# Early-region bias split: ScalarE adds the constant to the upper 64 partitions, TensorE and VectorE handle only the lower 64, with retimed catch-up steps

A Trainium2 kernel in raw Bass, reviewed for correctness before it was run.

## The reference

~~~python
import numpy as np
import jax
import jax.numpy as jnp
def _softmax(x, axis=-1):
    return jax.nn.softmax(x, axis=axis)
def _gelu(x):
    return jax.nn.gelu(x, approximate=True)
def _silu(x):
    return jax.nn.silu(x)
def _sigmoid(x):
    return jax.nn.sigmoid(x)
def _layernorm(x, axis=-1, eps=1e-05):
    m = jnp.mean(x, axis=axis, keepdims=True)
    v = jnp.var(x, axis=axis, keepdims=True)
    return (x - m) / jnp.sqrt(v + eps)
def _scatter_add(tgt, idx, src, axis=0):
    return tgt.at[idx].add(src)
def _segment_sum(src, seg, n):
    return jax.ops.segment_sum(src, seg, n)
kernel_name = 'mk_conv_seq_d2_conv_nchw16_r2_356d16'
def setup_inputs(seed: int=0):
    np.random.seed(seed)
    _w = jnp.asarray
    def _rec_inputs():
        import jax
        import jax.numpy as jnp
        _gk = jax.random.key(seed)
        x = -7.109e-05 + 0.9999 * jax.random.normal(jax.random.fold_in(_gk, 1), (1, 16, 1024, 1024), jnp.float32)
        return x
    x = _rec_inputs()
    def _L0_conv_setup():
        import jax, jax.numpy as jnp
        import numpy as np
        EPS = 1e-06
        key = jax.random.key(seed)
        k0, k1, k2 = jax.random.split(key, 3)
        B, H, S, MW = (1, 16, 1024, 32)
        x = jax.random.normal(k0, (B, H, S, S), dtype=jnp.float32)
        W1 = jax.random.normal(k1, (1, MW), dtype=jnp.float32)
        b1 = jnp.zeros((MW,), dtype=jnp.float32)
        W2 = jax.random.normal(k2, (MW, H), dtype=jnp.float32) * (1.0 / np.sqrt(MW))
        b2 = jnp.zeros((H,), dtype=jnp.float32)
        c = jnp.float32(0.1)
        L_multiplier = jnp.float32(1.0)
        init_L = jnp.float32(512.0)
        return {'x': x, 'W1': W1, 'b1': b1, 'W2': W2, 'b2': b2, 'c': c, 'L_multiplier': L_multiplier, 'init_L': init_L}
    _L0_conv_all = _L0_conv_setup()
    _L0_conv_in = {k: v for k, v in _L0_conv_all.items() if k in ('W1', 'b1', 'W2', 'b2', 'c', 'L_multiplier', 'init_L')}
    del _L0_conv_all
    def _L1_conv_setup():
        import jax, jax.numpy as jnp
        import numpy as np
        B, N, T, S = (1, 16, 1024, 1024)
        G, I = (1, 2)
        M = N // G
        key = jax.random.key(seed)
        ks = jax.random.split(key, 8)
        return {'inputs': jax.random.normal(ks[0], (B, N, T, S), dtype=jnp.float32), 'qw1': jax.random.normal(ks[1], (B, T, G, I, M), dtype=jnp.float32) * 0.05, 'qw2': jax.random.normal(ks[2], (B, T, G, I, M), dtype=jnp.float32) * 0.05, 'kw1': jax.random.normal(ks[3], (B, S, G, I, M), dtype=jnp.float32) * 0.05, 'kw2': jax.random.normal(ks[4], (B, S, G, I, M), dtype=jnp.float32) * 0.05, 'qdd': jax.random.normal(ks[5], (B, T, G, M), dtype=jnp.float32) * 0.05, 'kdd': jax.random.normal(ks[6], (B, S, G, M), dtype=jnp.float32) * 0.05, 'w': jax.random.normal(ks[7], (G, M, M), dtype=jnp.float32) * 0.02}
    _L1_conv_all = _L1_conv_setup()
    _L1_conv_in = {k: v for k, v in _L1_conv_all.items() if k in ('qw1', 'qw2', 'kw1', 'kw2', 'qdd', 'kdd', 'w')}
    del _L1_conv_all
    return {'x': x, 'L0_conv_W1': _L0_conv_in['W1'], 'L0_conv_b1': _L0_conv_in['b1'], 'L0_conv_W2': _L0_conv_in['W2'], 'L0_conv_b2': _L0_conv_in['b2'], 'L0_conv_c': _L0_conv_in['c'], 'L0_conv_L_multiplier': _L0_conv_in['L_multiplier'], 'L0_conv_init_L': _L0_conv_in['init_L'], 'L1_conv_qw1': _L1_conv_in['qw1'], 'L1_conv_qw2': _L1_conv_in['qw2'], 'L1_conv_kw1': _L1_conv_in['kw1'], 'L1_conv_kw2': _L1_conv_in['kw2'], 'L1_conv_qdd': _L1_conv_in['qdd'], 'L1_conv_kdd': _L1_conv_in['kdd'], 'L1_conv_w': _L1_conv_in['w']}
def reference(x, L0_conv_W1, L0_conv_b1, L0_conv_W2, L0_conv_b2, L0_conv_c, L0_conv_L_multiplier, L0_conv_init_L, L1_conv_qw1, L1_conv_qw2, L1_conv_kw1, L1_conv_kw2, L1_conv_qdd, L1_conv_kdd, L1_conv_w):
    import jax
    import jax.numpy as jnp
    def _L0_conv_ref(x, W1, b1, W2, b2, c, L_multiplier, init_L):
        import jax, jax.numpy as jnp
        import numpy as np
        EPS = 1e-06
        S = x.shape[-1]
        idx = jnp.arange(S)
        rel = jnp.tril(idx[:, None] - idx[None, :]).astype(jnp.float32)
        threshold = jnp.abs(L_multiplier * init_L)
        pos = jnp.maximum(rel.max(axis=-1), threshold)[:, None]
        nd = jnp.log(jnp.abs(c * rel) + 1.0) / (jnp.log(jnp.abs(c * pos) + 1.0) + EPS)
        nd = nd.astype(x.dtype)
        h = jax.nn.relu(nd[..., None] * W1[0] + b1)
        bias = jnp.einsum('qkm,mh->qkh', h, W2) + b2
        return x + bias.transpose(2, 0, 1)[None]
    def _L1_conv_ref(inputs, qw1, qw2, kw1, kw2, qdd, kdd, w):
        import jax, jax.numpy as jnp
        import numpy as np
        B, N, T, S = (1, 16, 1024, 1024)
        G, I = (1, 2)
        M = N // G
        b, n, t, s = inputs.shape
        g, m = (w.shape[0], w.shape[1])
        x = inputs.reshape(b, g, m, t, s)
        wi = w + jnp.eye(m, dtype=w.dtype)
        ret = jnp.einsum('BGMTS,GMN->BGNTS', x, wi)
        hq = jnp.einsum('BGMTS,BTGIM->BGITS', x, qw1)
        ret = ret + jnp.einsum('BGITS,BTGIM->BGMTS', hq, qw2)
        hk = jnp.einsum('BGMTS,BSGIM->BGITS', x, kw1)
        ret = ret + jnp.einsum('BGITS,BSGIM->BGMTS', hk, kw2)
        ret = ret + jnp.einsum('BGMTS,BTGM->BGMTS', x, qdd)
        ret = ret + jnp.einsum('BGMTS,BSGM->BGMTS', x, kdd)
        return ret.reshape(b, n, t, s)
    def _gn(v, G=8, eps=1e-05):
        B_, C_, H_, W_ = v.shape
        g = v.reshape(B_, G, C_ // G, H_, W_)
        m = jnp.mean(g, axis=(2, 3, 4), keepdims=True)
        s = jnp.var(g, axis=(2, 3, 4), keepdims=True)
        return ((g - m) / jnp.sqrt(s + eps)).reshape(v.shape)
    def _ln_c(v, eps=1e-06):
        m = jnp.mean(v, axis=1, keepdims=True)
        s = jnp.var(v, axis=1, keepdims=True)
        return (v - m) / jnp.sqrt(s + eps)
    def _ln_t(v, eps=1e-05):
        m = jnp.mean(v, axis=-1, keepdims=True)
        s = jnp.var(v, axis=-1, keepdims=True)
        return (v - m) / jnp.sqrt(s + eps)
    def _to_tokens(v):
        B_, C_, H_, W_ = v.shape
        return v.reshape(B_, C_, H_ * W_).transpose(0, 2, 1)
    def _from_tokens(t, like):
        B_, C_, H_, W_ = like.shape
        return t.transpose(0, 2, 1).reshape(B_, C_, H_, W_)
    x = _L0_conv_ref(x, L0_conv_W1, L0_conv_b1, L0_conv_W2, L0_conv_b2, L0_conv_c, L0_conv_L_multiplier, L0_conv_init_L)
    x = _L1_conv_ref(x, L1_conv_qw1, L1_conv_qw2, L1_conv_kw1, L1_conv_kw2, L1_conv_qdd, L1_conv_kdd, L1_conv_w)
    return x
_drawn_inputs = setup_inputs
def setup_inputs(seed=0):
    import zlib
    import numpy as np
    out = dict(_drawn_inputs(seed))
    spreads = {'L0_conv_b1': (0.0, 0.1), 'L0_conv_b2': (0.0, 0.1)}
    factors = {'L1_conv_qw1': 4.033, 'L1_conv_qw2': 4.011, 'L1_conv_kw1': 3.98, 'L1_conv_kw2': 3.996}
    for name, (base, spread) in spreads.items():
        noise = np.random.default_rng([zlib.crc32(name.encode()), seed]).standard_normal(out[name].shape)
        drawn = base * np.exp(spread * noise) if base else spread * noise
        out[name] = jnp.asarray(drawn.astype(out[name].dtype))
    for name, factor in factors.items():
        out[name] = (out[name] * factor).astype(out[name].dtype)
    return out
~~~

## The kernel before

This version passed the check below.

~~~python
import concourse.bass as bass
from concourse import mybir
F32 = mybir.dt.float32
ALU = mybir.AluOpType
ACT = mybir.ActivationFunctionType
P = 128
H = 16
S = 1024
BLOCKS = P // H
W = S // BLOCKS
REGIONS = S // W
HID = 32
SLOTS = P // HID
ROWS = 8
COLS = ROWS * W
BANK = 512
CHUNK = 32
CHUNKS = W // CHUNK
LAG = CHUNK // ROWS
CATCH_UP = (8, 10, 12, 15)
RING = 4
PAIRS = CHUNK // (2 * ROWS)
TILES = W // ROWS
HALF = REGIONS // 2
SETUP_TILES = 2
TABLE = S + W - 1
DMA = 16
PER_CHUNK = BLOCKS * DMA
EPS = 1e-6
def build(nc, x, W1, b1, W2, b2, c, L_mult, init_L, qw1, qw2, kw1, kw2, qdd, kdd, w, out):
    a_mats = nc.dram_tensor("a_mats", (REGIONS, CHUNKS, H, H * CHUNK), F32, kind="Internal").ap()
    b_mats = nc.dram_tensor("b_mats", (BLOCKS, CHUNKS, H, H * CHUNK), F32, kind="Internal").ap()
    from contextlib import ExitStack
    with ExitStack() as ctx:
        def sb(name, shape):
            return ctx.enter_context(nc.sbuf_tensor(name, shape, F32))
        def sem(name):
            return ctx.enter_context(nc.semaphore(name))
        y = sb("y", [P, W, W])
        mixed = sb("mixed", [P, W, W])
        mats = sb("mats", [P, 2, P, CHUNK])
        x_last = sb("x_last", [P, CHUNK, W])
        hidden = sb("hidden", [P, RING, COLS])
        log_table = sb("log_table", [P, TABLE])
        row_scale = sb("row_scale", [P, S])
        w2_blocks = sb("w2_blocks", [P, 2, P])
        ident = sb("ident", [P, P])
        w1_col = sb("w1_col", [P, 1])
        b1_col = sb("b1_col", [P, 1])
        b2_col = sb("b2_col", [P, 2])
        relu_b1 = sb("relu_b1", [P, 1])
        zero_col = sb("zero_col", [P, 1])
        slot_col = sb("slot_col", [P, 1])
        c_col = sb("c_col", [P, 1])
        thr_col = sb("thr_col", [P, 3])
        a_inputs = sb("a_inputs", [P, 896])
        spare_b = mixed[:].rearrange("p t s -> p (t s)")
        spare_a = x_last[:].rearrange("p t s -> p (t s)")
        comp = {"a": spare_a[:, 0:2048], "b": spare_b[:, 0:2048]}
        term = {"a": spare_a[:, 2048:4096], "b": spare_b[:, 2048:4096]}
        turned = {"a": term["a"], "b": spare_b[:, 4096:6144]}
        first = {"a": a_inputs[:, 0:256], "b": spare_b[:, 6144:6400]}
        second = {"a": a_inputs[:, 256:512], "b": spare_b[:, 6400:6656]}
        diag = {"a": a_inputs[:, 512:640], "b": spare_b[:, 6656:6784]}
        w_eye = a_inputs[:, 640:896]
        main = ctx.enter_context(nc.psum_tensor("main", [P, 2, COLS], F32))
        bias = ctx.enter_context(nc.psum_tensor("bias", [P, 2, COLS], F32))
        weights_in = {"a": sem("weights_in_a"), "b": sem("weights_in_b")}
        consts_in = sem("consts_in")
        w2_in = sem("w2_in")
        w1_in = sem("w1_in")
        b2_in = sem("b2_in")
        zeroed = sem("zeroed")
        mats_zeroed = sem("mats_zeroed")
        indices_made = sem("indices_made")
        ident_made = sem("ident_made")
        dve_step = sem("dve_step")
        logs_wanted = sem("logs_wanted")
        logs_made = sem("logs_made")
        tables_made = sem("tables_made")
        comp_made = sem("comp_made")
        a_transposed = sem("a_transposed")
        a_turned = sem("a_turned")
        b_mats_out = sem("b_mats_out")
        a_mats_out = sem("a_mats_out")
        relu_b1_made = sem("relu_b1_made")
        const_bias_made = sem("const_bias_made")
        const_bias_read = sem("const_bias_read")
        x_in = [sem(f"x_in{i}") for i in range(CHUNKS)]
        mats_in = [sem(f"mats_in{i}") for i in range(2)]
        nd_ready = sem("nd_ready")
        nd_dve_ready = sem("nd_dve_ready")
        hidden_ready = sem("hidden_ready")
        hidden_used = sem("hidden_used")
        y_ready = sem("y_ready")
        main_ready = sem("main_ready")
        main_taken = sem("main_taken")
        out_done = sem("out_done")
        def region_tiles(k, T):
            return k * TILES + T
        def hidden_index(k, T, g, groups):
            if groups == 1:
                return k * TILES + T
            return (k - HALF) * (2 * TILES) + (HALF * TILES + g) + T * 2
        def hidden_slot(p, half, g, groups):
            return p * 2 + half if groups == 1 else 2 * half + g
        def nd_by_dve(T_half, g, groups):
            return groups == 2 and T_half == 1 and g == 1
        def nd_index(k, pair_of_tiles, T_half, g, groups):
            if groups == 1:
                return k * TILES + pair_of_tiles * 2 + T_half
            if nd_by_dve(T_half, g, groups):
                return (k - HALF) * (TILES // 2) + pair_of_tiles
            return (k - HALF) * (3 * TILES // 2) + pair_of_tiles * 3 + (HALF * TILES + 2 * T_half + g)
        def make_nd(eng, dst, t0, g):
            logs = log_table[:, bass.ds(t0 - SLOTS * W * g, ROWS)]
            scales = row_scale[:, bass.ds(t0, ROWS)]
            return eng.tensor_tensor(dst.rearrange("p (j s) -> p j s", j=ROWS),
                                     bass.AP(logs.tensor, logs.offset, [list(logs.ap[0]), [1, ROWS], [1, W]]),
                                     bass.AP(scales.tensor, scales.offset, [list(scales.ap[0]), [1, ROWS], [0, W]]),
                                     ALU.mult)
        def b_tile(k, T):
            return k * (2 * TILES) + (SETUP_TILES + T)
        def a_tile(k, T):
            return k * (2 * TILES) + (SETUP_TILES + TILES + T)
        def b_chunk(k, cc):
            return k * (2 * CHUNKS) + cc
        def a_chunk(k, cc):
            return k * (2 * CHUNKS) + (CHUNKS + cc)
        def tiles_before(chunk):
            return chunk * (2 * PAIRS) + SETUP_TILES
        def ring_use(chunk_of, k, cc):
            return k * CHUNKS + (chunk_of(0, cc) // 2 + 1)
        def wait(eng, semaphore, count):
            if not (isinstance(count, int) and count <= 0):
                eng.wait_ge(semaphore, count)
        def each_pair(eng, body, unrolled=False):
            if unrolled:
                for p in range(PAIRS):
                    body(p)
            else:
                with eng.Fori(0, PAIRS) as p:
                    body(p)
        def stages(eng, stage):
            stage(0, mix_a=False, groups=1)
            with eng.Fori(1, HALF) as k:
                stage(k, mix_a=True, groups=1)
            with eng.Fori(HALF, REGIONS) as k:
                stage(k, mix_a=True, groups=2)
            stage(REGIONS, mix_a=True, groups=0)
        def stage_steps(mix_a, groups):
            if not mix_a:
                return [(None, [T]) for T in range(TILES)]
            if not groups:
                return [(T, []) for T in range(TILES)]
            steps, done = [], 0
            for T in range(TILES):
                upto = T - LAG if T < TILES - len(CATCH_UP) else CATCH_UP[T - TILES + len(CATCH_UP)]
                steps.append((T, list(range(done, upto + 1))))
                done = max(done, upto + 1)
            return steps
        def rows(tile, first_row, n):
            return tile[:, bass.ds(first_row, n), :].rearrange("p t s -> p (t s)")
        def slot_of(ring, slot):
            return ring[:, bass.ds(slot, 1), :].rearrange("p o c -> p (o c)")
        block = ctx.enter_context(nc.Block())
        @block.sync
        def _(sp):
            def load_compact(part, v1, v2, vd):
                for dst, src in ((first[part], v1), (second[part], v2)):
                    sp.dma_start(dst.rearrange("p (b i) -> p b i", b=BLOCKS),
                                 src.rearrange("o (b p) g i m -> p (o b) (g i m)", p=P)).then_inc(weights_in[part], DMA)
                sp.dma_start(diag[part].rearrange("p (b m) -> p b m", b=BLOCKS),
                             vd.rearrange("o (b p) g m -> p (o b) (g m)", p=P)).then_inc(weights_in[part], DMA)
            def load_biases():
                for q in range(SLOTS):
                    part = slice(HID * q, HID * (q + 1))
                    sp.dma_start(w1_col[part, :], W1.rearrange("o m -> m o")).then_inc(w1_in, DMA)
                    sp.dma_start(b1_col[part, :], b1.rearrange("(m o) -> m o", o=1)).then_inc(w1_in, DMA)
            sp.dma_start(c_col[:], c.partition_broadcast(P)).then_inc(consts_in, DMA)
            sp.dma_start(thr_col[:, 0:1], L_mult.partition_broadcast(P)).then_inc(consts_in, DMA)
            sp.dma_start(thr_col[:, 1:2], init_L.partition_broadcast(P)).then_inc(consts_in, DMA)
            load_compact("b", kw1, kw2, kdd)
            load_biases()
            def load_x(k, cc):
                into = x_last[:] if cc == CHUNKS - 1 else y[:, cc * CHUNK:(cc + 1) * CHUNK, :]
                for b in range(BLOCKS):
                    sp.dma_start(into[H * b:H * (b + 1)],
                                 x[0, :, bass.ds(k * W + cc * CHUNK, CHUNK), b * W:(b + 1) * W]).then_inc(x_in[cc], DMA)
            def store(k, cc):
                sp.wait_ge(main_taken, tiles_before(a_chunk(k, cc) + 1))
                for b in range(BLOCKS):
                    sp.dma_start(out[0, :, bass.ds(k * W + cc * CHUNK, CHUNK), b * W:(b + 1) * W],
                                 mixed[H * b:H * (b + 1), cc * CHUNK:(cc + 1) * CHUNK, :]).then_inc(out_done, DMA)
            def load_mats(chunk_of, k, cc):
                wait(sp, main_ready, tiles_before(chunk_of(k, cc) - 1))
                slot = cc % 2
                for b in range(BLOCKS):
                    dst = mats[H * b:H * (b + 1), slot, H * b:H * (b + 1), :].rearrange("p n e -> p (n e)")
                    if chunk_of is b_chunk:
                        src = b_mats[b, cc]
                    else:
                        src = a_mats[bass.ds(k, 1), cc].rearrange("o m f -> (o m) f")
                    sp.dma_start(dst, src).then_inc(mats_in[slot], DMA)
            def save_mats(part, mat, taken, done):
                for half in range(2):
                    sp.wait_ge(taken, half + 1)
                    src = turned[part][:, half * COLS:(half + 1) * COLS].rearrange("p (j e) -> p j e", e=CHUNK)
                    dst = mat[:, :, half * (H // 2):(half + 1) * (H // 2), :].rearrange(
                        "b j m (n e) -> (m n) (b j) e", e=CHUNK)
                    sp.dma_start(dst, src).then_inc(done, DMA)
            def stage(k, mix_a, groups):
                if mix_a:
                    if groups:
                        sp.wait_ge(y_ready, region_tiles(k, 0))
                        load_x(k, CHUNKS - 1)
                    load_mats(a_chunk, k - 1, 0)
                    load_mats(a_chunk, k - 1, 1)
                else:
                    load_x(k, 0)
                    sp.wait_ge(zeroed, 2)
                    for q in range(SLOTS):
                        sp.dma_start(bass.AP(w2_blocks, HID * q * 2 * P + H * q, [[2 * P, HID], [P + P // 2, 2], [1, H]]),
                                     bass.AP(W2.tensor, W2.offset, [[H, HID], [0, 2], [1, H]])).then_inc(w2_in, DMA)
                    load_compact("a", qw1, qw2, qdd)
                    sp.dma_start(w_eye, w.rearrange("g m n -> g (m n)").partition_broadcast(P))\
                        .then_inc(weights_in["a"], DMA)
                    for b in range(BLOCKS):
                        sp.dma_start(b2_col[H * b:H * (b + 1), 0:1], b2.rearrange("(h o) -> h o", o=1)).then_inc(b2_in, DMA)
                    for cc in range(1, CHUNKS):
                        load_x(k, cc)
                    save_mats("b", b_mats, main_taken, b_mats_out)
                    sp.wait_ge(b_mats_out, 2 * DMA)
                    sp.wait_ge(mats_zeroed, 2)
                for cc in range(CHUNKS):
                    if mix_a:
                        if groups and cc < CHUNKS - 1:
                            sp.wait_ge(main_ready, tiles_before(a_chunk(k - 1, cc) + 1))
                            load_x(k, cc)
                        if cc + 2 < CHUNKS:
                            load_mats(a_chunk, k - 1, cc + 2)
                        elif groups:
                            load_mats(b_chunk, k, cc + 2 - CHUNKS)
                        store(k - 1, cc)
                    elif cc < 2:
                        load_mats(b_chunk, k, cc)
                if groups:
                    load_mats(b_chunk, k, 2)
                    if not mix_a:
                        save_mats("a", a_mats, a_turned, a_mats_out)
                    load_mats(b_chunk, k, 3)
                if not mix_a:
                    sp.wait_ge(a_mats_out, 2 * DMA)
            stages(sp, stage)
            sp.wait_ge(out_done, REGIONS * CHUNKS * PER_CHUNK)
        @block.gpsimd
        def _(pool):
            nc.gpsimd.iota(log_table[:], pattern=[[1, TABLE]], base=-(W - 1), channel_multiplier=0,
                           allow_small_or_imprecise_dtypes=True).then_inc(indices_made, 1)
            pool.wait_ge(indices_made, 1)
            for q in range(SLOTS):
                nc.gpsimd.iota(slot_col[HID * q:HID * (q + 1), :], pattern=[[1, 1]], base=W * q,
                               channel_multiplier=0, allow_small_or_imprecise_dtypes=True).then_inc(indices_made, 1)
            pool.wait_ge(indices_made, SLOTS + 1)
            nc.gpsimd.memset(ident[:], 0.0).then_inc(ident_made, 1)
            pool.wait_ge(ident_made, 1)
            nc.gpsimd.affine_select(out=ident[:], in_=ident[:], compare_op=ALU.not_equal, fill=1.0, base=0,
                                    pattern=[[-1, P]], channel_multiplier=1).then_inc(ident_made, 1)
            pool.wait_ge(ident_made, 2)
            pool.wait_ge(tables_made, 1)
            pool.wait_ge(logs_made, 2)
            def stage(k, mix_a, groups):
                if not groups:
                    return
                for cc in range(CHUNKS):
                    def pair(p):
                        for half in range(2):
                            T = p * 2 + (2 * PAIRS * cc + half)
                            for g in range(groups):
                                if nd_by_dve(half, g, groups):
                                    continue
                                wait(pool, hidden_used, hidden_index(k, T, g, groups) - (RING - 1))
                                make_nd(pool, slot_of(hidden, hidden_slot(p, half, g, groups)), k * W + T * ROWS, g)\
                                    .then_inc(nd_ready, 1)
                    each_pair(pool, pair, unrolled=(not mix_a and cc == 0))
            stages(pool, stage)
        @block.scalar
        def _(act):
            def zero_mats(slot):
                part = mats[:, slot].rearrange("p n e -> p (n e)")
                nc.scalar.activation(part, zero_col[:].to_broadcast([P, P * CHUNK]), ACT.Copy).then_inc(mats_zeroed, 1)
            act.wait_ge(zeroed, 1)
            zero_mats(0)
            act.wait_ge(logs_wanted, 1)
            nc.scalar.activation(row_scale[:], row_scale[:], ACT.Ln, bias=1.0, scale=c_col[:, 0:1]).then_inc(logs_made, 1)
            act.wait_ge(logs_wanted, 2)
            nc.scalar.activation(log_table[:], log_table[:], ACT.Ln, bias=1.0, scale=c_col[:, 0:1]).then_inc(logs_made, 1)
            act.wait_ge(w1_in, 2 * SLOTS * DMA)
            nc.scalar.activation(relu_b1[:], b1_col[:], ACT.Relu).then_inc(relu_b1_made, 1)
            zero_mats(1)
            def stage(k, mix_a, groups):
                if not groups:
                    return
                for cc in range(CHUNKS):
                    def pair(p):
                        for half in range(2):
                            T = p * 2 + (2 * PAIRS * cc + half)
                            for g in range(groups):
                                made = nd_index(k, p + PAIRS * cc, half, g, groups)
                                act.wait_ge(nd_dve_ready if nd_by_dve(half, g, groups) else nd_ready, made + 1)
                                tile = slot_of(hidden, hidden_slot(p, half, g, groups))
                                nc.scalar.activation(tile, tile, ACT.Relu, bias=b1_col[:, 0:1],
                                                     scale=w1_col[:, 0:1]).then_inc(hidden_ready, 1)
                    each_pair(act, pair, unrolled=(not mix_a and cc == 0))
                    if not mix_a and cc == 0:
                        for half in range(2):
                            act.wait_ge(main_ready, half + 1)
                            nc.scalar.activation(turned["b"][:, half * COLS:(half + 1) * COLS], slot_of(main, half),
                                                 ACT.Copy).then_inc(main_taken, 1)
                if mix_a:
                    act.wait_ge(out_done, k * (CHUNKS * PER_CHUNK))
                else:
                    act.wait_ge(b_mats_out, 2 * DMA)
                with act.Fori(0, TILES // 2) as p:
                    for half in range(2):
                        T = p * 2 + half
                        act.wait_ge(main_ready, b_tile(k, T) + 1)
                        nc.scalar.activation(mixed[:, :, bass.ds(T * ROWS, ROWS)],
                                             slot_of(main, half).rearrange("p (s t) -> p t s", s=ROWS),
                                             ACT.Copy).then_inc(main_taken, 1)
            stages(act, stage)
        @block.vector
        def _(dve):
            steps = [0]
            def step(instruction):
                steps[0] += 1
                instruction.then_inc(dve_step, 1)
                dve.wait_ge(dve_step, steps[0])
            def absolute(ap):
                return dve.scalar_tensor_tensor(out=ap, in0=ap, scalar=-1.0, in1=ap, op0=ALU.mult, op1=ALU.max)
            dve.memset(zero_col[:], 0.0).then_inc(zeroed, 1)
            dve.memset(w2_blocks[:], 0.0).then_inc(zeroed, 1)
            dve.wait_ge(consts_in, 3 * DMA)
            step(absolute(c_col[:]))
            step(dve.tensor_tensor(thr_col[:, 2:3], thr_col[:, 0:1], thr_col[:, 1:2], ALU.mult))
            step(absolute(thr_col[:, 2:3]))
            dve.wait_ge(indices_made, SLOTS + 1)
            step(dve.tensor_scalar(row_scale[:], log_table[:, W - 1:], thr_col[:, 2:3], None, ALU.max))
            dve.sem_inc(logs_wanted, 1)
            dve.tensor_scalar(log_table[:], log_table[:], slot_col[:, 0:1], 0.0, ALU.subtract, ALU.max)\
               .then_inc(logs_wanted, 1)
            def square(ap):
                return ap.rearrange("p (b m n) -> p b m n", b=BLOCKS, m=H)
            def rank_one(part, i, dst):
                shape = [P, BLOCKS, H, H]
                u = first[part].rearrange("p (b i m) -> p b i m", b=BLOCKS, i=2)[:, :, i, :]
                v = second[part].rearrange("p (b i m) -> p b i m", b=BLOCKS, i=2)[:, :, i, :]
                return dve.tensor_tensor(square(dst), u.unsqueeze(3).to_broadcast(shape),
                                         v.unsqueeze(2).to_broadcast(shape), ALU.mult)
            def diagonal(ap, blocks):
                return bass.AP(ap.tensor, ap.offset, [list(ap.ap[0]), [H * H, blocks], [H + 1, H]])
            def compact(part):
                dve.wait_ge(weights_in[part], DMA * (3 + (part == "a")))
                if part == "a":
                    eye = diagonal(w_eye, 1)
                    step(dve.tensor_scalar(eye, eye, 1.0, None, ALU.add))
                rank_one(part, 0, comp[part])
                step(rank_one(part, 1, term[part]))
                step(dve.tensor_tensor(comp[part], comp[part], term[part], ALU.add))
                if part == "a":
                    whole = comp[part].rearrange("p (b f) -> p b f", b=BLOCKS)
                    step(dve.tensor_tensor(whole, whole, w_eye.unsqueeze(1).to_broadcast([P, BLOCKS, H * H]), ALU.add))
                on = diagonal(comp[part], BLOCKS)
                dve.tensor_tensor(on, on, diag[part].rearrange("p (b m) -> p b m", b=BLOCKS), ALU.add)\
                   .then_inc(comp_made, 1)
            dve.wait_ge(logs_made, 1)
            step(dve.tensor_scalar(row_scale[:], row_scale[:], EPS, None, ALU.add))
            dve.reciprocal(row_scale[:], row_scale[:]).then_inc(tables_made, 1)
            compact("b")
            dve.wait_ge(b2_in, BLOCKS * DMA)
            step(dve.tensor_copy(b2_col[:, 1:2], b2_col[:, 0:1]))
            dve.wait_ge(const_bias_made, 1)
            dve.tensor_tensor(b2_col[P // 2:, 1:2], b2_col[P // 2:, 0:1], bias[P // 2:, 1, 0:1], ALU.add)\
               .then_inc(const_bias_read, 1)
            dve.wait_ge(const_bias_read, 1)
            def finish_tile(k, T, half):
                dve.wait_ge(main_taken, b_tile(k, TILES - 1) + 1)
                dve.wait_ge(main_ready, a_tile(k, T) + 1)
                dve.tensor_tensor(rows(mixed, T * ROWS, ROWS), slot_of(main, half), rows(mixed, T * ROWS, ROWS),
                                  ALU.add).then_inc(main_taken, 1)
            def add_bias(k, cc, T, half, groups):
                dve.wait_ge(x_in[cc], k * PER_CHUNK + PER_CHUNK)
                dve.wait_ge(hidden_used, hidden_index(k, T, groups - 1, groups) + 1)
                falling = bass.AP(bias, half * COLS + W - 1, [[2 * COLS, P], [W, ROWS], [-1, W]])
                y_rows = y[:, bass.ds(T * ROWS, ROWS), :]
                x_rows = x_last[:, bass.ds(T * ROWS - cc * CHUNK, ROWS), :] if cc == CHUNKS - 1 else y_rows
                dve.scalar_tensor_tensor(out=y_rows, in0=falling, scalar=b2_col[:, 2 - groups:3 - groups], in1=x_rows,
                                         op0=ALU.add, op1=ALU.add).then_inc(y_ready, 1)
            def stage(k, mix_a, groups):
                for a, biases in stage_steps(mix_a, groups):
                    for T in biases:
                        if groups == 2 and T % 2 == 0:
                            n = hidden_index(k, T + 1, 1, groups)
                            dve.wait_ge(hidden_used, n - (RING - 1))
                            make_nd(dve, hidden[:, 3, :], k * W + (T + 1) * ROWS, 1).then_inc(nd_dve_ready, 1)
                    if a is not None:
                        finish_tile(k - 1, a, a % 2)
                    for T in biases:
                        add_bias(k, T // (2 * PAIRS), T, T % 2, groups)
                if not mix_a:
                    compact("a")
                    for half in range(2):
                        dve.wait_ge(a_transposed, half + 1)
                        dve.tensor_copy(turned["a"][:, half * COLS:(half + 1) * COLS], slot_of(bias, half))\
                           .then_inc(a_turned, 1)
            stages(dve, stage)
        @block.tensor
        def _(pe):
            def transposes(part, psum, ready):
                pe.wait_ge(comp_made, 1 + (part == "a"))
                for half in range(2):
                    for b in range(BLOCKS):
                        at = (2 * b + half) * P
                        mm = pe.transpose(psum[:, half, b * P:(b + 1) * P], comp[part][:, at:at + P], ident[:])
                    mm.then_inc(ready, 1)
            pe.wait_ge(ident_made, 2)
            transposes("b", main, main_ready)
            pe.wait_ge(w2_in, SLOTS * DMA)
            pe.wait_ge(relu_b1_made, 1)
            for g in range(2):
                mm = pe.matmul(bias[:, 1, 0:1], w2_blocks[:, g, :], relu_b1[:, 0:1], start=(g == 0), stop=(g == 1))
            mm.then_inc(const_bias_made, 1)
            pe.wait_ge(const_bias_read, 1)
            def a_rows(k, cc, T, half, first_row):
                pe.wait_ge(main_taken, a_tile(k, T) - 1)
                for j in range(ROWS):
                    mm = pe.matmul(main[:, half, j * W:(j + 1) * W],
                                   mats[:, cc % 2, :, first_row + j], y[:, T * ROWS + j, :], start=True, stop=True)
                mm.then_inc(main_ready, 1)
            def bias_tile(k, T, groups):
                half, p = T % 2, T % (2 * PAIRS) // 2
                wait(pe, y_ready, region_tiles(k, T) - 1)
                pe.wait_ge(hidden_ready, hidden_index(k, T, groups - 1, groups) + 1)
                for at in range(0, COLS, BANK):
                    for g in range(groups):
                        part = slice(0, P) if groups == 1 else slice(P // 2 * g, P // 2 * (g + 1))
                        mm = pe.matmul(bias[part, half, at:at + BANK], w2_blocks[:, g, part],
                                       hidden[:, hidden_slot(p, half, g, groups), at:at + BANK],
                                       start=True, stop=True)
                        if at == COLS - BANK:
                            mm.then_inc(hidden_used, 1)
            def stage(k, mix_a, groups):
                for a, biases in stage_steps(mix_a, groups):
                    if a is not None:
                        cc = a // (2 * PAIRS)
                        if a % (2 * PAIRS) == 0:
                            pe.wait_ge(mats_in[cc % 2], ring_use(a_chunk, k - 1, cc) * PER_CHUNK)
                        a_rows(k - 1, cc, a, a % 2, a * ROWS - cc * CHUNK)
                    for T in biases:
                        bias_tile(k, T, groups)
                if not groups:
                    return
                pe.wait_ge(y_ready, region_tiles(k, TILES))
                for cc in range(CHUNKS):
                    pe.wait_ge(mats_in[cc % 2], ring_use(b_chunk, k, cc) * PER_CHUNK)
                    def columns(p):
                        for half in range(2):
                            T = p * 2 + (2 * PAIRS * cc + half)
                            pe.wait_ge(main_taken, b_tile(k, T) - 1)
                            for j in range(ROWS):
                                at = p * (2 * ROWS) + (half * ROWS + j)
                                mm = pe.matmul(main[:, half, j * W:(j + 1) * W], mats[:, cc % 2, :, at],
                                               y[:, :, cc * CHUNK + at],
                                               start=True, stop=True)
                            mm.then_inc(main_ready, 1)
                    each_pair(pe, columns, unrolled=True)
                    if not mix_a and cc == 1:
                        transposes("a", bias, a_transposed)
            stages(pe, stage)
_INS = ["x", "L0_conv_W1", "L0_conv_b1", "L0_conv_W2", "L0_conv_b2", "L0_conv_c", "L0_conv_L_multiplier",
        "L0_conv_init_L", "L1_conv_qw1", "L1_conv_qw2", "L1_conv_kw1", "L1_conv_kw2", "L1_conv_qdd", "L1_conv_kdd",
        "L1_conv_w"]
def kernel(**inputs):
    import numpy as np
    import concourse.bacc as bacc
    from concourse.bass_utils import run_bass_kernel_spmd
    nc = bacc.Bacc("TRN2", target_bir_lowering=False, num_devices=1)
    arrays, args = {}, []
    for name in _INS:
        a = np.ascontiguousarray(inputs[name])
        if a.ndim < 2 and a.size == 1:
            a = a.reshape(1, 1)
        arrays[f"in_{name}"] = a
        args.append(nc.dram_tensor(f"in_{name}", a.shape, mybir.dt.from_np(a.dtype), kind="ExternalInput").ap())
    result = nc.dram_tensor("out_mixed", (1, H, S, S), F32, kind="ExternalOutput").ap()
    build(nc, *args, result)
    r = run_bass_kernel_spmd(nc, [arrays], core_ids=[0])
    return r.results[0]["out_mixed"]
~~~

## The change

In regions 0 to 3 every key column of blocks 4 to 7 lies above the diagonal, so the position bias there is one constant per head. The change lets ScalarE add that constant to the upper 64 partitions, one 32-row chunk at a time, and counts the chunks in `y_const_ready`. TensorE puts the two 512-column halves of the remaining bias tile on different partition halves, and VectorE adds them to the lower 64 partitions with two half-length instructions. The last four bias tiles of a stage move behind the row mixing.

~~~diff
--- before.py
+++ after.py
@@ -16,9 +16,9 @@
 BANK = 512
 CHUNK = 32
 CHUNKS = W // CHUNK
 LAG = CHUNK // ROWS
-CATCH_UP = (8, 10, 12, 15)
+CATCH_UP = (8, 9, 10, 11)
 RING = 4
 PAIRS = CHUNK // (2 * ROWS)
 TILES = W // ROWS
 HALF = REGIONS // 2
@@ -92,8 +92,9 @@
         nd_dve_ready = sem("nd_dve_ready")
         hidden_ready = sem("hidden_ready")
         hidden_used = sem("hidden_used")
         y_ready = sem("y_ready")
+        y_const_ready = sem("y_const_ready")
         main_ready = sem("main_ready")
         main_taken = sem("main_taken")
         out_done = sem("out_done")
         def region_tiles(k, T):
@@ -157,9 +158,11 @@
             for T in range(TILES):
                 upto = T - LAG if T < TILES - len(CATCH_UP) else CATCH_UP[T - TILES + len(CATCH_UP)]
                 steps.append((T, list(range(done, upto + 1))))
                 done = max(done, upto + 1)
+            steps += [(None, [T]) for T in range(done, TILES)]
             return steps
+        low_half, high_half = slice(0, P // 2), slice(P // 2, P)
         def rows(tile, first_row, n):
             return tile[:, bass.ds(first_row, n), :].rearrange("p t s -> p (t s)")
         def slot_of(ring, slot):
             return ring[:, bass.ds(slot, 1), :].rearrange("p o c -> p (o c)")
@@ -211,8 +214,9 @@
                     sp.dma_start(dst, src).then_inc(done, DMA)
             def stage(k, mix_a, groups):
                 if mix_a:
                     if groups:
+                        sp.wait_ge(y_const_ready, k * CHUNKS if groups == 1 else HALF * CHUNKS)
                         sp.wait_ge(y_ready, region_tiles(k, 0))
                         load_x(k, CHUNKS - 1)
                     load_mats(a_chunk, k - 1, 0)
                     load_mats(a_chunk, k - 1, 1)
@@ -316,8 +320,17 @@
                         for half in range(2):
                             act.wait_ge(main_ready, half + 1)
                             nc.scalar.activation(turned["b"][:, half * COLS:(half + 1) * COLS], slot_of(main, half),
                                                  ACT.Copy).then_inc(main_taken, 1)
+                        act.wait_ge(const_bias_read, 1)
+                    if groups == 1:
+                        act.wait_ge(x_in[cc], k * PER_CHUNK + PER_CHUNK)
+                        if mix_a:
+                            act.wait_ge(main_ready, tiles_before(a_chunk(k - 1, cc) + 1))
+                        chunk = y[high_half, cc * CHUNK:(cc + 1) * CHUNK, :]
+                        x_chunk = x_last[high_half] if cc == CHUNKS - 1 else chunk
+                        nc.scalar.activation(chunk, x_chunk, ACT.Identity, bias=b2_col[high_half, 1:2])\
+                            .then_inc(y_const_ready, 1)
                 if mix_a:
                     act.wait_ge(out_done, k * (CHUNKS * PER_CHUNK))
                 else:
                     act.wait_ge(b_mats_out, 2 * DMA)
@@ -387,16 +400,27 @@
                 dve.wait_ge(main_taken, b_tile(k, TILES - 1) + 1)
                 dve.wait_ge(main_ready, a_tile(k, T) + 1)
                 dve.tensor_tensor(rows(mixed, T * ROWS, ROWS), slot_of(main, half), rows(mixed, T * ROWS, ROWS),
                                   ALU.add).then_inc(main_taken, 1)
+            def falling(half, first_col, first_partition, partitions, n_rows):
+                return bass.AP(bias, first_partition * 2 * COLS + half * COLS + first_col + W - 1,
+                               [[2 * COLS, partitions], [W, n_rows], [-1, W]])
             def add_bias(k, cc, T, half, groups):
                 dve.wait_ge(x_in[cc], k * PER_CHUNK + PER_CHUNK)
                 dve.wait_ge(hidden_used, hidden_index(k, T, groups - 1, groups) + 1)
-                falling = bass.AP(bias, half * COLS + W - 1, [[2 * COLS, P], [W, ROWS], [-1, W]])
-                y_rows = y[:, bass.ds(T * ROWS, ROWS), :]
-                x_rows = x_last[:, bass.ds(T * ROWS - cc * CHUNK, ROWS), :] if cc == CHUNKS - 1 else y_rows
-                dve.scalar_tensor_tensor(out=y_rows, in0=falling, scalar=b2_col[:, 2 - groups:3 - groups], in1=x_rows,
-                                         op0=ALU.add, op1=ALU.add).then_inc(y_ready, 1)
+                x_of, first = (x_last, T * ROWS - cc * CHUNK) if cc == CHUNKS - 1 else (y, T * ROWS)
+                if groups == 2:
+                    dve.scalar_tensor_tensor(out=y[:, T * ROWS:(T + 1) * ROWS, :], in0=falling(half, 0, 0, P, ROWS),
+                                             scalar=b2_col[:, 0:1], in1=x_of[:, first:first + ROWS, :],
+                                             op0=ALU.add, op1=ALU.add).then_inc(y_ready, 1)
+                    return
+                for n in range(2):
+                    top = n * (ROWS // 2)
+                    add = dve.scalar_tensor_tensor(
+                        out=y[low_half, T * ROWS + top:T * ROWS + top + ROWS // 2, :],
+                        in0=falling(half, n * BANK, n * (P // 2), P // 2, ROWS // 2), scalar=b2_col[low_half, 0:1],
+                        in1=x_of[low_half, first + top:first + top + ROWS // 2, :], op0=ALU.add, op1=ALU.add)
+                add.then_inc(y_ready, 1)
             def stage(k, mix_a, groups):
                 for a, biases in stage_steps(mix_a, groups):
                     for T in biases:
                         if groups == 2 and T % 2 == 0:
@@ -442,10 +466,10 @@
                 wait(pe, y_ready, region_tiles(k, T) - 1)
                 pe.wait_ge(hidden_ready, hidden_index(k, T, groups - 1, groups) + 1)
                 for at in range(0, COLS, BANK):
                     for g in range(groups):
-                        part = slice(0, P) if groups == 1 else slice(P // 2 * g, P // 2 * (g + 1))
-                        mm = pe.matmul(bias[part, half, at:at + BANK], w2_blocks[:, g, part],
+                        into = low_half if (g if groups == 2 else at // BANK) == 0 else high_half
+                        mm = pe.matmul(bias[into, half, at:at + BANK], w2_blocks[:, g, P // 2 * g:P // 2 * (g + 1)],
                                        hidden[:, hidden_slot(p, half, g, groups), at:at + BANK],
                                        start=True, stop=True)
                         if at == COLS - BANK:
                             mm.then_inc(hidden_used, 1)
@@ -460,8 +484,10 @@
                         bias_tile(k, T, groups)
                 if not groups:
                     return
                 pe.wait_ge(y_ready, region_tiles(k, TILES))
+                if groups == 1:
+                    pe.wait_ge(y_const_ready, k * CHUNKS + CHUNKS)
                 for cc in range(CHUNKS):
                     pe.wait_ge(mats_in[cc % 2], ring_use(b_chunk, k, cc) * PER_CHUNK)
                     def columns(p):
                         for half in range(2):
~~~

## The check

The check is the build for the chip, then a run in the instruction-level simulator with its race detector on. The run must end, and the outputs must be finite and agree with the reference within bounds. The ways it can end:

A. it passes
B. a data race: two accesses to the same memory (SBUF, PSUM or DRAM) that nothing orders, a PSUM bank conflict among them
C. a semaphore race: a wait that different increments can meet, or an increment or clear that is not ordered with a wait and can change what the wait sees
D. deadlock or hang: instructions wait on each other for ever, whether the build finds the cycle, the simulator stops, or the run times out
E. NaN or inf turns up in an output or on the way
F. wrong values: finite, but they differ from the reference by more than the check allows
G. a read of memory that was never written or still holds another tile's data, or an access out of bounds
H. the build refuses the kernel: no space, an operand or instruction that the hardware rules do not allow, or a check of the builder such as low-precision accumulation
I. the chip stops the program with an error

## The review, before the run

**Least trusted place: `x_last` in stage 0.** This buffer has two lives. It holds x rows 96 to 127 of a region, and through `spare_a` it is also `comp["a"]` (elements 0:2048) and `term["a"]` (2048:4096) on all 128 partitions.

Before the change, the stage-0 readers of the x rows were VectorE's own `add_bias` calls. VectorE's own `dve_step` wait in `compact("a")` then protected the write of `comp["a"]` that follows them. Now ScalarE reads `x_last[high_half]` as well, in `nc.scalar.activation(chunk, x_chunk, ACT.Identity, ...)` at cc = 3.

What VectorE waits for before `rank_one("a", 0, comp["a"])`:
- `x_in[3]` >= 128, which is the load and not ScalarE's read.
- `hidden_used` >= 16. Through `hidden_ready`, this proves only that ScalarE's ReLU of tile 15 is done. The Identity comes after that ReLU in ScalarE's stream.
- `weights_in["a"]` >= 64, which is DMA only, and then `dve_step`, which is VectorE's own.

None of these follows the Identity. `y_const_ready` is awaited by SP (`k * CHUNKS`, stages 1 and later) and by PE (`k * CHUNKS + CHUNKS`, before the columns), never by VectorE. PE's wait orders the later transposes and `turned["a"]`, but not the rank-one writes.

The overlap is also plausible in time. The Identity covers 4096 elements per partition, about 3.6 µs. Two fp32 bias matmuls and two 512-element adds take roughly 3 µs before `compact("a")` starts. It is an unordered write after read on partitions 64 to 127.

**Checked and found safe**
- `x_last` in later stages: SP waits for `y_const_ready` (4k, or 16 from region 4 on) before `load_x(k, CHUNKS - 1)`. The counts match four increments per stage over k = 0 to 3.
- `y[high_half]`: ScalarE waits for `x_in[cc]`. With `mix_a` it also waits for `main_ready` at `tiles_before(a_chunk(k - 1, cc) + 1)`; for cc = 3 this is 32k+2 = `a_tile(k-1,15)+1`. PE reads the columns only after `y_const_ready` 4k+4.
- ScalarE and VectorE write disjoint partitions of `y`.
- `b2_col[high_half, 1:2]`: `act.wait_ge(const_bias_read, 1)` orders it after VectorE's write.
- Steps: T = 4 to 15 carry biases 0 to 11, then `(None, [12])` to `(None, [15])`. Every bias tile occurs once, and both consumers test `a is not None`.
- Deadlock: at the end of chunk cc, ScalarE waits for row tiles up to 4cc+3. PE needs only biases up to 4cc-2 before the last of them, and their ReLUs are already issued. The ring of four admits tiles 4cc to 4cc+3 once biases up to 4cc-1 are used. No cycle appears.
- VectorE's `make_nd` for T+1 needs bias T-1 used, and its own preceding `add_bias` has already waited for that.
- Bias PSUM: columns 0:512 go to partitions 0 to 63 and columns 512:1024 to 64 to 127. `falling(half, n * BANK, n * (P // 2), ...)` reads exactly those, so the unwritten quarters are never read. Banks alternate by `half`, and the `y_ready` wait still protects tile T-2.
- `hidden_used` rises once per tile on the last matmul; `y_ready` rises on the second add, in engine order.
- Operand rules: the Trainium skill's "VectorE: DVE Perf Modes" says the back end compares the start partitions of SBUF inputs. Here `in1` and the scalar both start at 0, and the input starting at 64 is in PSUM. A small chance of refusal remains.
- Numerics: relative distance 0 gives relu(b1)·W2 + b2, which is what column 1 of `b2_col` holds. The lower half uses plain b2, as before.

Chances: A 6%, B 85%, C 1%, D 2%, E 0.5%, F 2%, G 0.5%, H 2.5%, I 0.5%.

Forecast: B

## The result

The version failed with a data race.

~~~text
RaceCondition: Single-core race (core 0)
WRITE(x_last) without proper synchronization with prior op READ(x_last) which is Activation instruction #27, but this WRITE is only synchronized with Activation instructions through #26.
Prior Instruction I-2100 : ACT Activation wait:S[x_in3]>=128 out=[dt.float32@y_set+1060864:[[16384, 64], [1, 4096]]] in=[dt.float32@x_last_set+262144:[[4096, 64], [1, 4096]], dt.float32@b2_col_set+129:[[2, 64], [1, 1]], 1, 0] func=ActivationFunctionType.Identity  update:S[y_const_ready]++1
Current Instruction I-2677 : DVE TensorTensor wait:S[dve_step]>=9 out=[dt.float32@x_last_set:[[4096, 128], [1, 2048]]] in=[dt.float32@a_inputs_set:[[896, 128], [32, 8], [1, 16], [0, 16]], dt.float32@a_inputs_set+256:[[896, 128], [32, 8], [0, 16], [1, 16]]] op=AluOpType.mult 
~~~

## The repair

A later version passed the same check. Against the failing version:

~~~diff
--- before.py
+++ after.py
@@ -17,7 +17,7 @@
 CHUNK = 32
 CHUNKS = W // CHUNK
 LAG = CHUNK // ROWS
-CATCH_UP = (8, 9, 10, 11)
+CATCH_UP = (8, 10, 12, 15)
 RING = 4
 PAIRS = CHUNK // (2 * ROWS)
 TILES = W // ROWS
@@ -215,8 +215,7 @@
             def stage(k, mix_a, groups):
                 if mix_a:
                     if groups:
-                        sp.wait_ge(y_const_ready, k * CHUNKS if groups == 1 else HALF * CHUNKS)
-                        sp.wait_ge(y_ready, region_tiles(k, 0))
+                        sp.wait_ge(main_ready, b_tile(k - 1, 0) + 1)
                         load_x(k, CHUNKS - 1)
                     load_mats(a_chunk, k - 1, 0)
                     load_mats(a_chunk, k - 1, 1)
@@ -432,6 +431,7 @@
                     for T in biases:
                         add_bias(k, T // (2 * PAIRS), T, T % 2, groups)
                 if not mix_a:
+                    dve.wait_ge(y_const_ready, CHUNKS)
                     compact("a")
                     for half in range(2):
                         dve.wait_ge(a_transposed, half + 1)
~~~

## Which parts matter

Each of these was run through the same check:

- only the part of the repair at lines 20 to 20 (from `CATCH_UP = (8, 9, 10, 11)`) of the failing version: failed with a data race, as before
- only the part of the repair at lines 218 to 219 (from `sp.wait_ge(y_const_ready, k * CHUNKS if groups == 1 else HALF * CHUNKS`) of the failing version: failed with a data race, as before
- only the part of the repair at lines 435 to 435 (from `compact("a")`) of the failing version: passed the check

## Why

**Two uses of one buffer.** `x_last` holds x rows 96 to 127 of a region. It is also scratch for the compact matrices: `spare_a` is a view of it, `comp["a"]` is elements 0 to 2047 and `term["a"]` is elements 2048 to 4095, on all 128 partitions. `compact("a")` writes them at the end of stage 0.

**What the change broke.** Before it, VectorE read all 128 partitions of `x_last` in its own `add_bias` calls, ahead of `compact("a")` in its own stream. For regions 0 to 3 the change moved the reading of partitions 64 to 127 to ScalarE:

`x_chunk = x_last[high_half] if cc == CHUNKS - 1 else chunk`

The new counter `y_const_ready` was awaited on SP and on PE, but not on VectorE.

**The message, read against the code.** The prior instruction reads `x_last_set+262144`, and 64 × 4096 = 262144. It writes `y_set+1060864`, which is 64 × 16384 + 96 × 128. Together with `S[x_in3]>=128`, that is the Identity of stage 0 at cc = 3.

The current instruction waits for `dve_step>=9`. The steps before it are four on the constants and `row_scale`, one for EPS, two in `compact("b")`, one copy into `b2_col`, and one for `eye`. So it is `rank_one(part, 0, comp[part])` of `compact("a")`. The overlap is elements 0 to 2047 on partitions 64 to 127.

**Why #26 and not #27.** ScalarE's activations count as follows:
- 1 to 5: set-up.
- 6 to 9: ReLUs of tiles 0 to 3; 10 and 11: `turned["b"]`; 12: Identity.
- 13 to 16 and 17; 18 to 21 and 22: the next two chunks.
- 23 to 26: ReLUs of tiles 12 to 15; 27: the last Identity.

The last `add_bias` waits for `hidden_used` >= 16. PE raises that only after `hidden_ready` >= 16, which is ReLU #26. VectorE's remaining waits, on `weights_in["a"]` and `dve_step`, say nothing of ScalarE. Its knowledge of ScalarE therefore ends one instruction too early.

**What repairs it.** The line is `dve.wait_ge(y_const_ready, CHUNKS)` before `compact("a")`. In stage 0 the counter rises once per chunk, so it reaches 4 only when #27 completes. That puts a completed read ahead of the write, which cures the fault and does not merely silence the check. The write of `term["a"]` comes later in VectorE's stream and is covered too. This part alone passed the check.

**What has nothing to do with it.**
- `CATCH_UP`: `stage_steps` returns early when `mix_a` is false, so stage 0 never uses it. Alone it failed as before, and the wait alone passed with the failing version's values in place.
- The SP wait: it runs only when `mix_a` is true, after stage 0. The new wait is for region k−1's first column tile, which PE issues only after its own waits on `y_ready` and, with one group, `y_const_ready`. Alone it failed as before.

**Not settled.** No run shows whether the two instructions overlapped in time or whether any output value was wrong. The check stopped at the missing order.

## On a chip

It could do harm: the Trainium skill's "Trainium Architecture — The Big Picture" says that engines run in parallel and that unsynchronised access to the same memory is a real hazard. If VectorE's write overtook ScalarE's read, the overtaken elements of `y` on partitions 64 to 127 of region 0 would be built from values of `compact("a")` instead of x, with finite wrong values: in rows 96 to 111 through `comp["a"]`, and in rows 112 to 127 if the write of `term["a"]` overtook the read too. Whether the timing on a chip lets that happen is not shown.

## The review in hindsight

The review named the fault, the buffer and the two instructions. The deciding step was to list what VectorE waits for in stage 0 before `rank_one("a", 0, comp["a"])` and ask of each wait which ScalarE instruction it follows. It found that `hidden_used` "proves only that ScalarE's ReLU of tile 15 is done" and that the Identity comes after that ReLU. That is the message's "#26" against "#27".

It also looked for the consumers of `y_const_ready` and found SP and PE but "never by VectorE". The repair part that passed alone adds exactly that wait.

One weak point did no harm. The estimate that two fp32 bias matmuls and two adds take "roughly 3 µs" has no quoted rate behind it for the fp32 matmuls. The finding does not need it, because the missing order is a fault whatever the durations. The places it listed as safe agree with the run in which only the new wait was added and the check passed.

## What to carry to other kernels

When work moves from one engine to another, list every buffer the moved instruction reads, under all its names, and find the next writer of each. An order that came from one engine's own stream and its own waits is gone when one of the two instructions moves, and has to be replaced by a wait that follows the completion of the earlier instruction, directly or through other engines. A semaphore raised by the instruction just before it in that engine's stream does not cover it: here the known order ended at #26 and the read was #27.
